# A change to a kernel

A Trainium2 kernel in raw Bass. Each change is traced through the code before it is run; then its result is given, and at the end why.

## The inputs

From the reference program:

~~~python
kernel_name = 'mk_lm_tower_d1_tok_ids768_r4_fb9ed2'
~~~

The reference program's inputs, by name, type and shape:

~~~text
x: int32 [32, 128]
mask_BS_i1_0: int32 [32, 128]
fside_BSS_graph: float32 [32, 128, 128]
L0_tok_tok_emb: float32 [30522, 192]
L0_tok_seg_emb: float32 [2, 192]
L0_tok_pos_emb: float32 [128, 192]
L0_tok_dense_w: float32 [192, 192]
L0_tok_dense_b: float32 [192]
L0_tok_ln_gamma: float32 [192]
L0_tok_ln_beta: float32 [192]
L0_attn_Wq: float32 [192, 768]
L0_attn_bq: float32 [768]
L0_attn_Wk: float32 [192, 768]
L0_attn_bk: float32 [768]
L0_attn_Wv: float32 [192, 768]
L0_attn_bv: float32 [768]
L0_attn_Wo: float32 [768, 192]
L0_attn_bo: float32 [192]
L0_ffn_Wr: float32 [8, 192]
L0_ffn_Wi: float32 [8, 768, 192]
L0_ffn_bi: float32 [8, 768]
L0_ffn_Wo: float32 [8, 192, 768]
L0_ffn_bo: float32 [8, 192]
~~~

## The kernel

This version passes the check below. Parts that the changes do not touch are left out, as marked.

~~~python
import concourse.bass as bass
from concourse import mybir
from contextlib import ExitStack
f32 = mybir.dt.float32
f32r = mybir.dt.float32r
bf16 = mybir.dt.bfloat16
i32 = mybir.dt.int32
ALU = mybir.AluOpType
ACT = mybir.ActivationFunctionType
AX = mybir.AxisListType
P = 128
B, S, D = 32, 128, 192
DC = D // 2
NH, HD = 12, 64
A = NH * HD
AC = A // P
HALF = 32
BAND = 2 * HALF + 1
NP = B // 2
SLOT = HALF + S
PITCH = NH * SLOT
HEAD_PAIRS = ((0, 4), (4, 6))
NE, F = 8, 768
FC = F // P
T = B * S
REGION = T + P
NOWHERE = NE * REGION
SLOTS = NOWHERE + P
TILES = (2 * T + NE * (P - 1)) // P
NO_TOKEN = 2 * T
STEPS = T // P
KU = 4
PARTS = 2 + 5
XROW = 256
LOWEST = -3.0e38
TERMS = ((0, 0, P), (1, 1, P), (2, 0, P), (0, 2, P), (3, 3, 97))
UP_TERMS = ((0, 0, P), (1, 1, P), (2, 0, P), (0, 2, P), (3, 3, 66))
BATCHES = ((0, 4), (4, 8), (8, 11), (11, 13), (13, 15), (15, 16))
LAST_STEP = B + 3
def ring_order():
    order = [("qk", 0, j) for j in range(6)]
    for s in range(LAST_STEP):
# ... lines 43 to 47 left out
            row = [u[0], q[0], u[1], v[0], u[2], q[1], v[1], q[2], v[2]]
        else:
            row = [u[0], q[0], u[1], q[1], u[2], v[0], q[2]]
        order += [x for x in row if x]
    return {x: i for i, x in enumerate(order)}
RING = ring_order()
RING_BANKS = 3
SEG_MADE, IDENT_MADE, PADS_MADE, EMPTY_MADE, ALL_MADE = 3, 6, 7, 9, 32
CHOICE_OPS, PLACE_OPS = 12, 8
RAW_AT = {2 * i: i for i in range(2 * NE)}
IN_STEPS = 4
CHOOSE_AT = {2 * q1 + 3: b for b, (q0, q1) in enumerate(BATCHES[:IN_STEPS])}
PLACE_AT = {2 * q1 + 5: b for b, (q0, q1) in enumerate(BATCHES[:IN_STEPS])}
SCATTER_AT = {**{n + 14: (n,) for n in range(14)}, 28: (14, 15), 29: (16, 17), 30: (18, 19), 31: (20, 21)}
def attention_block(nc, dram, shared):
    (ident, row_of, expert_of, add_after, weights_in, w_in_all, w_out, out_split, tiles_of) = shared
    out, shear, slots, x2_rows, w_up = dram["out"], dram["shear"], dram["slots"], dram["x2_rows"], dram["w_up"]
    (w_q, w_k, qk_even, xT1, xT2, tok, emb, part, aggT, h0, hg, h1, x, graph, up_raw, up_hi,
     w_v, qk_odd, score, v, prob, probT, oT, xT0, h_res, h2, x2, x2T, w_dense) = tiles_of
    ctx = ExitStack()
    with ctx:
        def sb(name, shape, dt=f32):
            return ctx.enter_context(nc.sbuf_tensor(name, shape, dt))
        def sem(name):
            return ctx.enter_context(nc.semaphore(name))
        w_split = {"q": w_q, "k": w_k, "v": w_v}
        qk_of = (qk_even, qk_odd)
        xT = (xT0, xT1, xT2)
        flat = {"q": score[:].rearrange("p k h s -> p (k h s)"), "k": v[:].rearrange("p k a -> p (k a)"),
                "v": prob[:].rearrange("p k h s -> p (k h s)")}
        w_o = sb("w_o", [P, AC, D])
        w_router = sb("w_router", [DC, 2, NE])
        seg0_pos = sb("seg0_pos", [P, D])
        seg_diff = sb("seg_diff", [P, D])
        seg0 = sb("seg0", [P, D])
        gamma = sb("gamma", [P, D])
        beta = sb("beta", [P, D])
        attn_bo = sb("attn_bo", [P, D])
        before = sb("before", [P, P], bf16)
# ... lines 87 to 153 left out
        ps_s = ctx.enter_context(nc.psum_tensor("ps_s", [P, 1024], f32))
        ps_o = ctx.enter_context(nc.psum_tensor("ps_o", [P, 1024], f32))
        ps_r = [ctx.enter_context(nc.psum_tensor(f"ps_r{k}", [P, 512], f32)) for k in range(RING_BANKS)]
        ps_m = ctx.enter_context(nc.psum_tensor("ps_m", [P, 512], f32))
# ... lines 158 to 183 left out
        band_in = [sem(f"band_in{k}") for k in range(3)]
        max_done, sub_done, exp_done, norm_done, fill_done = (
            sem("max_done"), sem("sub_done"), sem("exp_done"), sem("norm_done"), sem("fill_done"))
        oT_mm, oT_ev, attn_mm = sem("oT_mm"), sem("oT_ev"), sem("attn_mm")
        h2_done, h2_rstd, x2_done = sem("h2_done"), sem("h2_rstd"), sem("x2_done")
        out_done = [sem(f"out_done{k}") for k in range(2)]
        x2_out = [sem(f"x2_out{k}") for k in range(2)]
        x2T_mm, x2T_ev, logit_mm, logits_in = sem("x2T_mm"), sem("x2T_ev"), sem("logit_mm"), sem("logits_in")
        choice, e_gap_done, any_done, rank_mm, rank_free, placed = (
            sem("choice"), sem("e_gap_done"), sem("any_done"), sem("rank_mm"), sem("rank_free"), sem("placed"))
        raw_in, raw_hi_done, raw_lo_done, split_out = sem("raw_in"), sem("raw_hi_done"), sem("raw_lo_done"), sem("split_out")
        scattered = sem("scattered")
        out_raw, out_hi = [sem(f"out_raw{e}") for e in range(NE)], sem("out_hi")
        plan = sem("plan")
        block = ctx.enter_context(nc.Block())
        def bcast(row):
            return bass.AP(row.tensor, row.offset, [[0, P]] + list(row.ap))
        def both(row):
            return row[:].unsqueeze(1).broadcast_to([P, 2, D])
        def all_heads(stat, w=BAND):
            return stat[:].unsqueeze(2).broadcast_to([P, NH, w])
        def product_done(eng, unit):
            u = RING[unit]
            eng.wait_ge(ring_mm[u % RING_BANKS], u // RING_BANKS + 1)
        def evicted(eng, unit):
            u = RING[unit]
            eng.wait_ge(ring_ev[u % RING_BANKS], u // RING_BANKS + 1)
        def bank_of(unit):
            return ps_r[RING[unit] % RING_BANKS]
        def freed(unit):
            return ring_ev[RING[unit] % RING_BANKS]
        def chunks(t, k, w):
            return t[:].rearrange("p (c s) -> p c s", s=w)[:, 0:k, :]
        def evict_qk(copy, p, j):
            unit = ("qk", p, j)
            dst = qk_of[p % 2][:, j // 3, 2 * (j % 3):2 * (j % 3) + 2, :]
            copy(dst, chunks(bank_of(unit), 2, 2 * S)).then_inc(freed(unit), 1)
        def evict_v(copy, n, half):
            unit = ("v", n, half)
            copy(v[:, n % 4, half * (A // 2):(half + 1) * (A // 2)], bank_of(unit)[:, 0:A // 2]).then_inc(freed(unit), 1)
        def evict_turn(copy, t, u):
            unit = ("turn", t, u)
            copy(probT[:, 4 * u:4 * u + 4, :], chunks(bank_of(unit), 4, S)).then_inc(freed(unit), 1)
        @block.sync
        def _(sp):
            def load_graph(a):
                if a >= 3:
                    sp.wait_ge(agg_mm, a - 2)
                sp.dma_start(graph[:, a % 3], dram["graphT"][2 * a:2 * a + 2].rearrange("n t s -> t n s")
                             ).then_inc(graph_in[a % 3], 16)
            def write_scores(s):
                sp.wait_ge(score_ev, 2 * s + 2)
                if s >= 2:
                    sp.wait_ge(band_in[(s - 2) % 3], 16 * ((s - 2) // 3 + 1))
                sp.dma_start(shear[s % 2, 0:P * PITCH].rearrange("(n h m) -> n h m", h=NH, m=SLOT)[:, :, HALF:SLOT],
                             score[:, s % 2]).then_inc(shear_out[s % 2], 16)
            def read_band(s):
                sp.wait_ge(shear_out[s % 2], 16 * (s // 2 + 1))
                if s >= 3:
                    product_done(sp, ("turn", s - 3, 0))
                    product_done(sp, ("turn", s - 3, 1))
                    product_done(sp, ("turn", s - 3, 2))
                sp.dma_start(prob[:, s % 3, :, 0:BAND],
                             bass.AP(shear.tensor, (s % 2) * (P * PITCH + HALF), [[PITCH + 1, P], [SLOT, NH], [1, BAND]])
                             ).then_inc(band_in[s % 3], 16)
            def store_h2(q):
                sp.wait_ge(h2_done, 6 * q + 6)
                sp.dma_start(out[2 * q * S:2 * (q + 1) * S, :].rearrange("(j s) d -> s j d", j=2), h2[:, q % 2]
                             ).then_inc(out_done[q % 2], 16)
            def store_x2(q):
                sp.wait_ge(x2_done, 2 * q + 2)
                rows = x2_rows[2 * q * S:2 * (q + 1) * S, :].rearrange("(j s) d -> s j d", j=2)
                sp.dma_start(rows[:, :, 0:D], x2[:, q % 2]).then_inc(x2_out[q % 2], 16)
                sp.dma_start(rows[:, :, D:XROW], x2[:, q % 2, :, 2 * D - XROW:D]).then_inc(x2_out[q % 2], 16)
# ... lines 258 to 304 left out
            def load_out(e):
                if e == 0:
# ... lines 307 to 315 left out
                    sp.wait_ge(split_out, 16 * PARTS * NE)
                sp.dma_start(w_out[:, e, :, D:2 * D].bitcast(f32), dram["wout"][e].rearrange("(c p) n -> p c n", p=P)
                             ).then_inc(out_raw[e], 16)
            def load_up(e):
                for half in range(2):
                    product_done(sp, ("v", B - 1, half))
                sp.dma_start(w_in_all[:, e, 0:3].bitcast(f32), w_up[e, 0:3].rearrange("c p f -> p c f")
                             ).then_inc(weights_in[e], 16)
                sp.dma_start(w_in_all[0:66, e, 3].bitcast(f32), w_up[e, 3, 0:66]).then_inc(weights_in[e], 16)
            for s in range(B):
                p, odd = s // 2, s % 2
# ... lines 327 to 344 left out
                    if s - 1 in RAW_AT:
                        store_split(RAW_AT[s - 1])
            store_h2(NP - 2)
            store_x2(NP - 2)
            for e in range(2):
                load_out(e)
            load_up(0)
            for e in range(2, NE):
                load_out(e)
            store_h2(NP - 1)
            store_x2(NP - 1)
            for k in range(2):
                sp.wait_ge(out_done[k], 16 * NP // 2)
                sp.wait_ge(x2_out[k], 32 * NP // 2)
        @block.gpsimd
        def _(pool):
            made = [0]
            def make(ins):
                made[0] += 1
                ins.then_inc(made_p, 1)
                pool.wait_ge(made_p, made[0])
            def gather(n):
                a, j = n // 2, n % 2
                if a >= 3:
                    pool.wait_ge(emb_done, 2 * (a - 3) + 2)
                pool.indirect_dma_start(tok[:, a % 3, j], None, dram["tok_emb"],
                                        bass.IndirectOffsetOnAxis(ap=ids[:, n:n + 1], axis=0)).then_inc(tok_in[a % 3], 16)
            def embed(a):
                pool.wait_ge(part_done, 2 * a + 2)
                pool.tensor_tensor(part[:], part[:], both(seg0_pos), ALU.add).then_inc(emb_done, 1)
# ... lines 375 to 380 left out
            def rstd0(a):
                pool.wait_ge(h0_done, 5 * a + 5)
                pool.tensor_scalar(h_ve[:], h_mv[:, :, 1], 1e-12, None, ALU.add).then_inc(h0_rstd, 1)
                pool.wait_ge(h0_rstd, 2 * a + 1)
                pool.tensor_tensor(h_rstd[:], h_ve[:], minus_half[:], ALU.pow).then_inc(h0_rstd, 1)
            def keep(a):
                pool.wait_ge(h1_done, 2 * a + 2)
                if a >= 4:
                    pool.wait_ge(h2_done, 6 * (a - 4) + 4)
                pool.tensor_tensor(h_res[:, a % 4], h1[:, a % 2], both(attn_bo), ALU.add).then_inc(kept, 1)
            def rstd1_(a):
                pool.wait_ge(h1_stat, 4 * a + 4)
                pool.tensor_scalar(ve1[:], mv1[:, :, 1], 1e-5, None, ALU.add).then_inc(h1_rstd, 1)
                pool.wait_ge(h1_rstd, 2 * a + 1)
                pool.tensor_tensor(rstd1[:], ve1[:], minus_half[:], ALU.pow).then_inc(h1_rstd, 1)
            def subtract_max(n):
                pool.wait_ge(max_done, 2 * n + 2)
                band = prob[:, n % 3, :, 0:BAND]
                pool.tensor_tensor(band, band, all_heads(band_max0[n % 2]), ALU.subtract).then_inc(sub_done, 1)
            def low_raw(i):
                pool.wait_ge(raw_hi_done, i + 1)
                n = (P, 65)[i % 2]
                pool.tensor_tensor(up_raw[0:n].bitcast(f32r), up_raw[0:n], up_hi[0:n].bitcast(f32),
                                   ALU.subtract).then_inc(raw_lo_done, 1)
            def rstd2_(q):
                pool.wait_ge(h2_done, 6 * q + 6)
                pool.tensor_scalar(ve2[:], mv2[:, :, 1], 1e-5, None, ALU.add).then_inc(h2_rstd, 1)
                pool.wait_ge(h2_rstd, 2 * q + 1)
                pool.tensor_tensor(rstd2[:], ve2[:], minus_half[:], ALU.pow).then_inc(h2_rstd, 1)
            def scatter(n):
                b = [i for i, (q0, q1) in enumerate(BATCHES) if q0 <= n // 2 < q1][0]
                pool.wait_ge(placed, PLACE_OPS * (b + 1))
                if n == 0:
                    pool.wait_ge(empty_out, 16)
                for c in range(2):
                    pool.indirect_dma_start(slots, bass.IndirectOffsetOnAxis(ap=pos[:, c, n:n + 1], axis=0),
                                            entry[:, c, n, :], None).then_inc(scattered, 16)
            pool.wait_ge(ids_in, 16)
            for n in range(6):
# ... lines 420 to 424 left out
            make(pool.tensor_tensor(seg0_pos[:], seg0_pos[:], seg0[:], ALU.add))
            assert made[0] == SEG_MADE
            make(pool.memset(minus_half[:], -0.5))
            make(pool.memset(ident[:], 0.0))
            make(pool.affine_select(out=ident[:], in_=ident[:], compare_op=ALU.not_equal, fill=1.0, base=0,
                                    pattern=[[-1, P]], channel_multiplier=1))
            assert made[0] == IDENT_MADE
            embed(0)
            make(pool.memset(probT[:, :, 0:HALF], 0.0))
            assert made[0] == PADS_MADE
            rstd0(0)
            embed(1)
# ... lines 437 to 440 left out
            make(pool.iota(empty.bitcast(i32).rearrange("p (r c) -> p r c", c=2)[:, :, 1], pattern=[[0, SLOTS // P]],
                           base=NO_TOKEN, channel_multiplier=0))
            assert made[0] == EMPTY_MADE
            rstd0(1)
            rstd1_(1)
# ... lines 446 to 467 left out
            make(pool.tensor_copy(adds_no[:], adds_i[:]))
            assert made[0] == ALL_MADE, made[0]
            for s in range(B):
                p, odd = s // 2, s % 2
# ... lines 472 to 491 left out
                    if a < NP:
                        keep(a)
                    if s + 8 < B:
                        gather(s + 8)
                    for n in SCATTER_AT.get(s, ()):
                        scatter(n)
            rstd2_(NP - 2)
            subtract_max(B - 1)
            for n in range(22, 26):
                scatter(n)
            rstd2_(NP - 1)
            for n in range(26, B):
                scatter(n)
            pool.wait_ge(scattered, 16 * 2 * B)
        @block.scalar
        def _(act):
            def copy(dst, src):
                return act.activation(dst, src, ACT.Copy)
            def load_w(m):
                w, raw = dram["w" + m], flat[m]
                act.dma_start(raw[:, 0:A], w[0:P]).then_inc(w_in[m], 16)
                for r in (0, 64):
                    act.dma_start(raw[r:r + 64, A:2 * A], w[P:D]).then_inc(w_in[m], 16)
            def w_high(m):
                act.wait_ge(w_in[m], 48)
                copy(w_split[m][:, 0:2, :], flat[m][:, 0:2 * A].rearrange("p (c a) -> p c a", c=2)).then_inc(w_hi[m], 1)
            def bias_high(m):
                act.wait_ge(bias_in[m], 32)
                copy(w_split[m][64:97, 3, :], flat[m][64:97, 2 * A:3 * A]).then_inc(w_hi[m], 1)
            def segment(n):
                a, j = n // 2, n % 2
                if a:
                    act.wait_ge(emb_done, 2 * a)
                act.activation(part[:, j], seg_diff[:], ACT.Copy, scale=seg_f[:, n:n + 1]).then_inc(part_done, 1)
# ... lines 526 to 530 left out
            def high(a):
                act.wait_ge(xt_mm, a + 1)
                if a >= 3:
                    product_done(act, ("v", 2 * (a - 3) + 1, 0))
                    product_done(act, ("v", 2 * (a - 3) + 1, 1))
                copy(xT[a % 3][:, 0:2, :], chunks(ps_m, 2, 2 * S)).then_inc(x_hi, 1)
                copy(xT[a % 3][0:64, 3, :], ps_m[0:64, 2 * S:4 * S]).then_inc(x_hi, 1)
# ... lines 538 to 551 left out
            def fill(n):
                act.wait_ge(norm_done, 5 * n + 4)
                copy(prob[:, n % 3, :, BAND:S], all_heads(p_zero, S - BAND)).then_inc(fill_done, 1)
            def qk(p, j):
                product_done(act, ("qk", p, j))
                evict_qk(copy, p, j)
            def values(n, half):
                product_done(act, ("v", n, half))
                evict_v(copy, n, half)
            def turned(t, u):
                product_done(act, ("turn", t, u))
                evict_turn(copy, t, u)
# ... lines 564 to 574 left out
            def exp_gap(b):
                q0, q1 = BATCHES[b]
                m = 2 * (q1 - q0)
                act.wait_ge(choice, CHOICE_OPS * (b + 1))
                act.activation(e_gap[:, 0:m], gap[:, 0:m], ACT.Exp).then_inc(e_gap_done, 1)
# ... lines 580 to 584 left out
            def out_high(e):
                act.wait_ge(out_raw[e], 16)
                copy(w_out[:, e, :, 0:D], w_out[:, e, :, D:2 * D].bitcast(f32)).then_inc(out_hi, 1)
            for m in "qkv":
                load_w(m)
# ... lines 590 to 676 left out
            o_t(B - 2, 1)
            fill(B - 1)
            turned(B - 1, 0)
            turned(B - 1, 2)
            o_t(B - 1, 0)
            o_t(B - 1, 1)
            exp_gap(IN_STEPS)
            out_high(0)
            x2_t(NP - 1)
            for e in range(1, 4):
                out_high(e)
            exp_gap(IN_STEPS + 1)
            for e in range(4, NE):
                out_high(e)
        @block.vector
        def _(dve):
            def copy(dst, src):
                return dve.tensor_copy(dst, src)
            def w_low(m):
                w, raw = w_split[m], flat[m]
                dve.wait_ge(w_hi[m], 1)
                dve.tensor_tensor(w[:, 2, :], raw[:, 0:A], w[:, 0, :].bitcast(f32), ALU.subtract).then_inc(w_lo[m], 1)
                dve.tensor_tensor(w[0:64, 3, :], raw[0:64, A:2 * A], w[0:64, 1, :].bitcast(f32),
                                  ALU.subtract).then_inc(w_lo[m], 1)
            def bias_low(m):
                w, raw = w_split[m], flat[m]
                dve.wait_ge(w_hi[m], 2)
                dve.tensor_tensor(w[96:97, 3, :], raw[96:97, 2 * A:3 * A], w[96:97, 3, :].bitcast(f32),
                                  ALU.subtract).then_inc(w_lo[m], 1)
            def residual(a):
# ... lines 707 to 749 left out
            def qk(p, j):
                product_done(dve, ("qk", p, j))
                evict_qk(copy, p, j)
            def values(n, half):
                product_done(dve, ("v", n, half))
                evict_v(copy, n, half)
            def turned(t, u):
                product_done(dve, ("turn", t, u))
                evict_turn(copy, t, u)
# ... lines 759 to 802 left out
            def take_logits(q):
                dve.wait_ge(logit_mm, q + 1)
                copy(logits[:, 2 * q:2 * q + 2, :], ps_logits).then_inc(logits_in, 1)
            def choose(b):
# ... lines 807 to 809 left out
                def op(ins):
                    done[0] += 1
                    ins.then_inc(choice, 1)
                    dve.wait_ge(choice, done[0])
                def e_wide(stat):
                    return stat[:, 0:m].unsqueeze(2).broadcast_to([P, m, NE])
                order = first_is_high[:].unsqueeze(1).broadcast_to([P, m, NE])
                lg = logits[:, 2 * q0:2 * q1, :]
# ... lines 818 to 831 left out
                op(dve.tensor_tensor(gap[:, 0:m], top2[:, 0:m], top1[:, 0:m], ALU.subtract))
                assert done[0] == CHOICE_OPS * (b + 1)
            def place(b, first, rest):
                q0, q1 = BATCHES[b]
# ... lines 836 to 848 left out
                if not rest:
                    return
                op(dve.tensor_tensor(pick[:, 0, 0:m], where[:, 0:m], is_1[:, 0:m], ALU.mult), False)
                op(dve.tensor_tensor(pick[:, 1, 0:m], where[:, 0:m], is_2[:, 0:m], ALU.mult))
# ... lines 853 to 857 left out
                op(dve.tensor_tensor(entry[:, 1, 2 * q0:2 * q1, 0], entry[:, 0, 2 * q0:2 * q1, 0], e_gap[:, 0:m], ALU.mult))
                assert done[0] == PLACE_OPS * (b + 1)
            def out_low(e):
                dve.wait_ge(out_hi, e + 1)
                dve.tensor_tensor(w_out[:, e, :, D:2 * D], w_out[:, e, :, D:2 * D].bitcast(f32),
                                  w_out[:, e, :, 0:D].bitcast(f32), ALU.subtract).then_inc(out_split, 1)
            for m in "qkv":
                dve.memset(flat[m][64:P, 2 * A:3 * A], 0.0).then_inc(bias_zero, 1)
# ... lines 866 to 947 left out
            place(IN_STEPS + 1, True, True)
            planned = [0]
            def step_of(ins):
                planned[0] += 1
                ins.then_inc(plan, 1)
                dve.wait_ge(plan, planned[0])
            def per_expert(t_):
                return t_[:].unsqueeze(1).broadcast_to([P, TILES, NE])
            dve.wait_ge(rank_free, len(BATCHES))
            step_of(dve.tensor_tensor(count[:], route[:], base[:], ALU.subtract))
# ... lines 958 to 962 left out
                d = 1 << i
                step_of(dve.tensor_copy(upto[i + 1][:, 0:d], upto[i][:, 0:d]))
                step_of(dve.tensor_tensor(upto[i + 1][:, d:NE], upto[i][:, d:NE], upto[i][:, 0:NE - d], ALU.add))
            step_of(dve.tensor_scalar(jump[:], tiles[:], float(-P), float(REGION), ALU.mult, ALU.add))
            step_of(dve.tensor_tensor(passed[:], tile_no[:].unsqueeze(2).broadcast_to([P, TILES, NE]),
                                      per_expert(upto[3]), ALU.is_ge))
            step_of(dve.tensor_reduce(owner[:], passed[:], AX.X, ALU.add))
            step_of(dve.tensor_scalar(expert_of[:], owner[:], float(NE - 1), None, ALU.min))
            step_of(dve.tensor_tensor(jumps[:], passed[:], per_expert(jump), ALU.mult))
            step_of(dve.tensor_reduce(offset[:], jumps[:], AX.X, ALU.add))
            step_of(dve.tensor_tensor(row_f[:], offset[:], tile_row[:], ALU.add))
            step_of(dve.tensor_scalar(row_of[:], row_f[:], float(NOWHERE), None, ALU.min))
            step_of(dve.tensor_tensor(changed[:], owner[:, 1:TILES], owner[:, 0:TILES - 1], ALU.is_gt))
            step_of(dve.scalar_tensor_tensor(add_after[:], changed[:], 16.0, adds_no[:, 0:TILES - 1], ALU.mult, ALU.add))
        @block.tensor
        def _(pe):
            made = [0]
            def next_unit(unit):
                assert RING[unit] == made[0], (unit, RING[unit], made[0])
                made[0] += 1
                u = RING[unit]
                if u >= RING_BANKS:
                    pe.wait_ge(ring_ev[u % RING_BANKS], u // RING_BANKS)
                return ps_r[u % RING_BANKS], ring_mm[u % RING_BANKS]
            def mix(a):
                pe.wait_ge(emb_done, 2 * a + 2)
                pe.wait_ge(graph_in[a % 3], 16 * (a // 3 + 1))
                if a:
                    pe.wait_ge(x_lo, 2 * a)
                for j in range(2):
# ... lines 993 to 1003 left out
            def turn_x(a, routed=0):
                pe.wait_ge(x_done, 3 * a + 3)
                if routed:
                    pe.wait_ge(logits_in, routed)
                for i in range(4):
                    c, j = i // 2, i % 2
                    mm = pe.transpose(ps_m[:, i * S:(i + 1) * S], x[:, j, c * P:(c + 1) * P], ident[:])
                mm.then_inc(xt_mm, 1)
            def qk(p, j):
# ... lines 1013 to 1044 left out
            def turn_prob(t, u):
# ... lines 1046 to 1049 left out
                for h in range(4 * u, 4 * u + 4):
                    mm = pe.transpose(bank[:, (h % 4) * S:(h % 4 + 1) * S], prob[:, t % 3, h], ident[:])
                mm.then_inc(done, 1)
            def weigh(t, u):
                evicted(pe, ("turn", t, u))
                if u == 0:
                    evicted(pe, ("v", t, 0))
                    evicted(pe, ("v", t, 1))
                    if t:
                        pe.wait_ge(oT_ev, 2 * t - 1)
                if u == 2 and t:
                    pe.wait_ge(oT_ev, 2 * t)
                    pe.wait_ge(h2_done, 3 * t - 2)
                for h in range(4 * u, 4 * u + 4):
                    r = 64 * (h % 2)
                    mm = pe.matmul(ps_oT[r:r + 64, h // 2, :], v[:, t % 4, h * HD:(h + 1) * HD], probT[:, h, :],
                                   start=True, stop=True)
                if u:
                    mm.then_inc(oT_mm, 1)
# ... lines 1069 to 1073 left out
            def turn_x2(q, mixed, ranked_):
                pe.wait_ge(x2_done, 2 * q + 2)
                if ranked_:
                    pe.wait_ge(rank_free, ranked_)
                pe.wait_ge(h0_done, 5 * mixed - 4)
                if q:
                    pe.wait_ge(logits_in, q)
                for i in range(4):
                    j, c = i // 2, i % 2
                    mm = pe.transpose(ps_m[0:DC, i * S:(i + 1) * S], x2[:, q % 2, j, c * DC:(c + 1) * DC], ident[:])
                mm.then_inc(x2T_mm, 1)
            def router(q):
                pe.wait_ge(x2T_ev, q + 1)
                for j in range(2):
                    for c in range(2):
                        mm = pe.matmul(ps_logits[:, j], x2T[:, j, c, :], w_router[:, c, :], start=c == 0, stop=c == 1)
                mm.then_inc(logit_mm, 1)
            def rank(b, q):
                q0, q1 = BATCHES[b]
                m = 2 * (q1 - q0)
                some = is_any[b][:].rearrange("p j e -> p (j e)")
                pe.wait_ge(any_done, b + 1)
                pe.wait_ge(logits_in, min(q + 1, NP))
                pe.matmul(ps_m[:, 0:(m + 1) * NE], before[:], some, start=True, stop=False)
                for d in range(1, m + 1):
                    mm = pe.matmul(ps_m[:, d * NE:(m + 1) * NE], ones_bf[:], some[:, 0:(m + 1 - d) * NE],
                                   start=False, stop=d == m)
                mm.then_inc(rank_mm, 1)
# ... lines 1102 to 1191 left out
            turn_x2(NP - 2, NP, IN_STEPS)
            for u in range(3):
                weigh(B - 2, u)
            router(NP - 2)
            output(B - 2)
            for u in range(3):
                turn_prob(B - 1, u)
            for u in range(3):
                weigh(B - 1, u)
            output(B - 1)
            rank(IN_STEPS, NP - 2)
            turn_x2(NP - 1, NP, IN_STEPS + 1)
            router(NP - 1)
            rank(IN_STEPS + 1, NP - 1)
def expert_block(nc, dram, shared):
    ident, row_of, expert_of, add_after, weights_in, w_in, w_out, out_split = shared
    out, slots, x2_rows, w_up = dram["out"], dram["slots"], dram["x2_rows"], dram["w_up"]
    ctx = ExitStack()
    with ctx:
        def sb(name, shape, dt=f32):
            return ctx.enter_context(nc.sbuf_tensor("ffn_" + name, shape, dt))
        def sem(name):
            return ctx.enter_context(nc.semaphore("ffn_" + name))
        RING = 7
        AHEAD = 2
        GATHERED = 6
        PAIR_RING = 8
        out_b = sb("out_b", [P, NE, D])
        pair = sb("pair", [P, TILES, 2])
        x = [sb(f"x{k}", [P, XROW]) for k in range(RING)]
        xT = [sb(f"xT{k}", [P, 4, P], f32r) for k in range(3)]
        h = [sb(f"h{k}", [P, F]) for k in range(2)]
        hT_hi = sb("hT_hi", [P, FC, P], f32r)
        hT_lo = sb("hT_lo", [P, FC, P], f32r)
        y_part = sb("y_part", [P, D])
        y = sb("y", [P, D])
        yw = [sb(f"yw{k}", [P, D]) for k in range(3)]
        ps_xT = ctx.enter_context(nc.psum_tensor("ps_xT", [P, 512], f32))
        ps_h = [ctx.enter_context(nc.psum_tensor(f"ps_h{k}", [P, 1024], f32)) for k in range(2)]
        ps_hT = ctx.enter_context(nc.psum_tensor("ps_hT", [P, 1024], f32))
        ps_y = ctx.enter_context(nc.psum_tensor("ps_y", [P, 512], f32))
# ... lines 1233 to 1236 left out
        x_made = sem("x_made")
        pair_in = [sem(f"pair_in{k}") for k in range(PAIR_RING)]
        x_in = [sem(f"x_in{k}") for k in range(RING)]
        xT_mm = sem("xT_mm")
        x_hi = sem("x_hi")
        x_lo = sem("x_lo")
        h_mm = sem("h_mm")
        gelu_done = sem("gelu_done")
        hT_mm = sem("hT_mm")
        hT_high = sem("hT_high")
        hT_low = sem("hT_low")
        y_mm = sem("y_mm")
        y_done = sem("y_done")
        added = [sem(f"added{k}") for k in range(2)]
        block = ctx.enter_context(nc.Block())
        @block.sync
        def _(sp):
            def ready(e):
                sp.wait_ge(weights_in[e], 32)
                sp.wait_ge(out_split, e + 1)
                sp.sem_inc(w_ready, 1)
            def load_pair(t):
                if t >= PAIR_RING:
                    sp.wait_ge(pair_in[t % PAIR_RING], 16 * (t // PAIR_RING))
                at = sp.value_load(row_of[0:1, t:t + 1], min_val=0, max_val=NOWHERE)
                sp.dma_start(pair[:, t, :], slots[bass.ds(at, P), :]).then_inc(pair_in[t % PAIR_RING], 16)
            def load_up(e):
                sp.dma_start(w_in[:, e, 0:3].bitcast(f32), w_up[e, 0:3].rearrange("c p f -> p c f")
                             ).then_inc(weights_in[e], 16)
                sp.dma_start(w_in[0:66, e, 3].bitcast(f32), w_up[e, 3, 0:66]).then_inc(weights_in[e], 16)
            for t in range(4):
                load_pair(t)
            sp.dma_start(out_b[:], bass.AP(dram["bo"].tensor, 0, [[0, P], [D, NE], [1, D]])).then_inc(b_ready, 16)
            ready(0)
            for t in range(4, 12):
                load_pair(t)
            load_up(1)
            load_up(2)
            for t in range(12, 20):
                load_pair(t)
            ready(1)
            load_up(3)
            load_up(4)
            for t in range(20, 36):
                load_pair(t)
            ready(2)
            for e in range(5, NE):
                load_up(e)
            for t in range(36, TILES):
                load_pair(t)
            for e in range(3, NE):
                ready(e)
        @block.gpsimd
        def _(pool):
            def token(t):
                return pair[:, t, 1:2].bitcast(i32)
            def gather(t):
                k = t % RING
                pool.wait_ge(pair_in[t % PAIR_RING], 16 * (t // PAIR_RING + 1))
                if t >= RING:
                    pool.wait_ge(xT_mm, t - RING + 1)
                pool.indirect_dma_start(x[k][:], None, x2_rows, bass.IndirectOffsetOnAxis(ap=token(t), axis=0),
                                        bounds_check=T - 1, oob_is_err=False).then_inc(x_in[k], 16)
            def add(t):
                if t > 2:
                    landed = pool.value_load(add_after[0:1, t - 1:t], min_val=16, max_val=8 * TILES + 16)
                    pool.wait_ge(added[t % 2], 16 * (t // 2))
                    pool.wait_ge(added[(t - 1) % 2], landed)
                elif t:
                    pool.wait_ge(added[(t - 1) % 2], 16)
                pool.wait_ge(y_done, 3 * t + 3)
                pool.indirect_dma_start(out, bass.IndirectOffsetOnAxis(ap=token(t), axis=0), yw[t % 3][:], None,
                                        bounds_check=T - 1, oob_is_err=False, compute_op=ALU.add).then_inc(added[t % 2], 16)
            pool.wait_ge(x_made, RING)
            for t in range(GATHERED):
                gather(t)
            for t in range(TILES):
                if t + GATHERED < TILES:
                    gather(t + GATHERED)
                add(t)
            for k in range(2):
                pool.wait_ge(added[k], 16 * ((TILES + 1 - k) // 2))
        @block.scalar
        def _(act):
            def high(t):
                k = t % 3
                act.wait_ge(xT_mm, t + 1)
                if t >= 3:
                    act.wait_ge(h_mm, t - 2)
                act.activation(xT[k][:, 0:2, :], ps_xT[:, 0:2 * P].rearrange("p (c s) -> p c s", s=P),
                               ACT.Copy).then_inc(x_hi, 1)
                act.activation(xT[k][0:64, 3, :], ps_xB[0:64], ACT.Copy).then_inc(x_hi, 1)
            def gelu(t):
                act.wait_ge(h_mm, t + 1)
                if t >= 2:
                    act.wait_ge(hT_mm, 2 * t - 2)
                act.activation(h[t % 2][:], ps_h[t % 2][:, 0:F], ACT.Gelu).then_inc(gelu_done, 1)
            def h_high(t):
                for half, (c0, c1) in enumerate(((0, 4), (4, 6))):
                    act.wait_ge(hT_mm, 2 * t + half + 1)
                    if t:
                        act.wait_ge(y_mm, t)
                    act.activation(hT_hi[:, c0:c1, :], ps_hT[:, c0 * P:c1 * P].rearrange("p (c s) -> p c s", s=P),
                                   ACT.Copy).then_inc(hT_high, 1)
            for t in range(AHEAD):
                high(t)
            for t in range(TILES):
                gelu(t)
                if t + AHEAD < TILES:
                    high(t + AHEAD)
                h_high(t)
        @block.vector
        def _(dve):
            for k in range(RING):
                dve.memset(x[k][:], 0.0).then_inc(x_made, 1)
            for k in range(3):
                dve.memset(xT[k][64:66, 3, :].bitcast(f32), 1.0).then_inc(ones_made, 1)
            def low(t):
                k = t % 3
                dve.wait_ge(x_hi, 2 * t + 2)
                dve.tensor_tensor(xT[k][:, 2, :], ps_xA, xT[k][:, 0, :].bitcast(f32), ALU.subtract).then_inc(x_lo, 1)
                dve.tensor_tensor(xT[k][64:P, 1, :], ps_xB[64:P], xT[k][64:P, 1, :].bitcast(f32),
                                  ALU.subtract).then_inc(x_lo, 1)
            def h_low(t):
                for half, (c0, c1) in enumerate(((0, 4), (4, 6))):
                    dve.wait_ge(hT_high, 2 * t + half + 1)
                    dve.tensor_tensor(hT_lo[:, c0:c1, :], ps_hT[:, c0 * P:c1 * P].rearrange("p (c s) -> p c s", s=P),
                                      hT_hi[:, c0:c1, :].bitcast(f32), ALU.subtract).then_inc(hT_low, 1)
            def add_bias(t):
                e = dve.value_load(expert_of[0:1, t:t + 1], min_val=0, max_val=NE - 1)
                dve.wait_ge(y_mm, t + 1)
                dve.tensor_tensor(y_part[:], ps_y[:, D:2 * D],
                                  out_b[:, bass.ds(e, 1), :].rearrange("p o n -> p (o n)"), ALU.add).then_inc(y_done, 1)
                dve.wait_ge(y_done, 3 * t + 1)
                dve.tensor_tensor(y[:], ps_y[:, 0:D], y_part[:], ALU.add).then_inc(y_done, 1)
            def weigh(t):
                dve.wait_ge(y_done, 3 * t + 2)
                if t >= 3:
                    dve.wait_ge(added[(t - 3) % 2], 16 * ((t - 3) // 2 + 1))
                dve.tensor_scalar(yw[t % 3][:], y[:], pair[:, t, 0:1], None, ALU.mult).then_inc(y_done, 1)
            def out_low(e):
                dve.tensor_tensor(w_out[:, e, :, D:2 * D], w_out[:, e, :, D:2 * D].bitcast(f32),
                                  w_out[:, e, :, 0:D].bitcast(f32), ALU.subtract).then_inc(out_split, 1)
            for e in range(1, 5):
                out_low(e)
            for t in range(AHEAD):
                low(t)
            for e in range(5, NE):
                out_low(e)
            dve.wait_ge(b_ready, 16)
            for t in range(TILES):
                if t:
                    add_bias(t - 1)
                if t + AHEAD < TILES:
                    low(t + AHEAD)
                h_low(t)
                if t:
                    weigh(t - 1)
            add_bias(TILES - 1)
            weigh(TILES - 1)
        @block.tensor
        def _(pe):
            def turn_x(t):
                k = t % RING
                pe.wait_ge(x_in[k], 16 * (t // RING) + 16)
                if t:
                    pe.wait_ge(x_lo, 2 * (t - 1) + 2)
                pe.transpose(ps_xA, x[k][:, 0:P], ident[:])
                pe.transpose(ps_xB, x[k][:, P:XROW], ident[:]).then_inc(xT_mm, 1)
            def expert(t):
                return pe.value_load(expert_of[0:1, t:t + 1], min_val=0, max_val=NE - 1)
            def up(t, e):
                k = t % 3
                pe.wait_ge(w_ready, e + 1)
                pe.wait_ge(x_lo, 2 * t + 2)
                if t >= 2:
                    pe.wait_ge(gelu_done, t - 1)
                for c0, c1 in ((0, 512), (512, F)):
                    for i, (cx, cw, n) in enumerate(UP_TERMS):
                        mm = pe.matmul(ps_h[t % 2][:, c0:c1], xT[k][0:n, cx, :],
                                       w_in[0:n, bass.ds(e, 1), cw, c0:c1].rearrange("p o f -> p (o f)"),
                                       start=i == 0, stop=i == len(UP_TERMS) - 1)
                mm.then_inc(h_mm, 1)
            def turn_h(t):
                for half, (c0, c1) in enumerate(((0, 4), (4, 6))):
                    if half == 0:
                        pe.wait_ge(gelu_done, t + 1)
                    if t:
                        pe.wait_ge(hT_low, 2 * t - 1 + half)
                    for c in range(c0, c1):
                        mm = pe.transpose(ps_hT[:, c * P:(c + 1) * P], h[t % 2][:, c * P:(c + 1) * P], ident[:])
                    mm.then_inc(hT_mm, 1)
            def down(t, e):
                if t:
                    pe.wait_ge(y_done, 3 * (t - 1) + 2)
                for hT, done, n in ((hT_hi, hT_high, 2 * D), (hT_lo, hT_low, 256)):
                    for c in range(FC):
                        if c in (0, 4):
                            pe.wait_ge(done, 2 * t + (1 if c == 0 else 2))
                        mm = pe.matmul(ps_y[:, 0:n], hT[:, c, :],
                                       w_out[:, bass.ds(e, 1), c, 0:n].rearrange("p o n -> p (o n)"),
                                       start=c == 0 and hT is hT_hi, stop=c == FC - 1 and hT is hT_lo)
                mm.then_inc(y_mm, 1)
            pe.wait_ge(ones_made, 3)
            for t in range(AHEAD):
                turn_x(t)
            for t in range(TILES):
                if t:
                    turn_h(t - 1)
                up(t, expert(t))
                e = expert(t - 1) if t else None
                if t + AHEAD < TILES:
                    turn_x(t + AHEAD)
                if t:
                    down(t - 1, e)
            turn_h(TILES - 1)
            down(TILES - 1, expert(TILES - 1))
def tower(nc, dram):
    with ExitStack() as ctx:
        def sb(name, shape, dt=f32):
            return ctx.enter_context(nc.sbuf_tensor(name, shape, dt))
        def sem(name):
            return ctx.enter_context(nc.semaphore(name))
        ident = sb("ident", [P, P])
        row_of = sb("row_of", [P, TILES], i32)
        expert_of = sb("expert_of", [P, TILES], i32)
        weights_in = [sem(f"weights_in{e}") for e in range(NE)]
        add_after = sb("add_after", [P, TILES - 1], i32)
        out_split = sem("out_split")
        with ExitStack() as first_user:
            def first(name, shape, dt=f32):
                return first_user.enter_context(nc.sbuf_tensor(name, shape, dt))
            tiles_of = (
                first("w_q", [P, KU, A], f32r), first("w_k", [P, KU, A], f32r), first("qk_even", [P, 2, AC, 2 * S]),
                first("xT1", [P, 4, 2 * S], f32r), first("xT2", [P, 4, 2 * S], f32r), first("tok", [P, 3, 2, D]),
                first("emb", [P, 2, 2, D]), first("part", [P, 2, D]), first("aggT", [DC + 1, 2, 2, S]),
                first("h0", [P, 2, D]), first("hg", [P, 2, D]), first("h1", [P, 2, 2, D]), first("x", [P, 2, XROW]),
                first("graph", [P, 3, 2, S]), first("up_raw", [P, F]), first("up_hi", [P, F], f32r),
                first("w_v", [P, KU, A], f32r), first("qk_odd", [P, 2, AC, 2 * S]), first("score", [P, 2, NH, S]),
                first("v", [P, 4, A]), first("prob", [P, 3, NH, S]), first("probT", [P, NH, S]), first("oT", [P, AC, S]),
                first("xT0", [P, 4, 2 * S], f32r), first("h_res", [P, 4, 2, D]), first("h2", [P, 2, 2, D]),
                first("x2", [P, 2, 2, D]), first("x2T", [DC, 2, 2, S]), first("w_dense", [DC + 1, 2, D]))
        w_out = sb("w_out", [P, NE, FC, 2 * D], f32r)
        w_in_all = sb("w_in_all", [P, NE, KU, F], f32r)
        attention_block(nc, dram, (ident, row_of, expert_of, add_after, weights_in, w_in_all, w_out, out_split, tiles_of))
        expert_block(nc, dram, (ident, row_of, expert_of, add_after, weights_in, w_in_all, w_out, out_split))
def kernel(x, mask_BS_i1_0, fside_BSS_graph, L0_tok_tok_emb, L0_tok_seg_emb, L0_tok_pos_emb, L0_tok_dense_w,
           L0_tok_dense_b, L0_tok_ln_gamma, L0_tok_ln_beta, L0_attn_Wq, L0_attn_bq, L0_attn_Wk, L0_attn_bk,
           L0_attn_Wv, L0_attn_bv, L0_attn_Wo, L0_attn_bo, L0_ffn_Wr, L0_ffn_Wi, L0_ffn_bi, L0_ffn_Wo, L0_ffn_bo):
    import numpy as np
    import concourse.bacc as bacc
    from concourse import mybir as mb
    from concourse.bass_utils import run_bass_kernel_spmd
    def turned(a, *axes):
        return np.ascontiguousarray(np.transpose(np.asarray(a), axes))
    def as_is(a):
        return np.ascontiguousarray(np.asarray(a))
    arrays = {
        "ids": turned(x, 1, 0), "mask": turned(mask_BS_i1_0, 1, 0), "graphT": turned(fside_BSS_graph, 0, 2, 1),
        "tok_emb": as_is(L0_tok_tok_emb), "seg_emb": as_is(L0_tok_seg_emb), "pos_emb": as_is(L0_tok_pos_emb),
        "dense_w": as_is(L0_tok_dense_w), "dense_b": as_is(L0_tok_dense_b), "ln_gamma": as_is(L0_tok_ln_gamma),
        "ln_beta": as_is(L0_tok_ln_beta), "wq": as_is(L0_attn_Wq), "bq": as_is(L0_attn_bq), "wk": as_is(L0_attn_Wk),
        "bk": as_is(L0_attn_bk), "wv": as_is(L0_attn_Wv), "bv": as_is(L0_attn_bv), "wo": as_is(L0_attn_Wo),
        "attn_bo": as_is(L0_attn_bo), "router": turned(L0_ffn_Wr, 1, 0), "wi": turned(L0_ffn_Wi, 0, 2, 1),
        "bi": as_is(L0_ffn_bi), "wout": turned(L0_ffn_Wo, 0, 2, 1), "bo": as_is(L0_ffn_bo),
    }
    nc = bacc.Bacc("TRN2", target_bir_lowering=False, num_devices=1)
    dram = {n: nc.dram_tensor(f"in_{n}", a.shape, mb.dt.from_np(a.dtype), kind="ExternalInput").ap()
            for n, a in arrays.items()}
    dram["out"] = nc.dram_tensor("out_rows", (T, D), f32, kind="ExternalOutput").ap()
    dram["shear"] = nc.dram_tensor("shear", (2, P * PITCH + HALF), f32, kind="Internal").ap()
    dram["w_up"] = nc.dram_tensor("w_up", (NE, KU, P, F), f32, kind="Internal").ap()
    dram["slots"] = nc.dram_tensor("slots", (SLOTS, 2), f32, kind="Internal").ap()
    dram["x2_rows"] = nc.dram_tensor("x2_rows", (T, XROW), f32, kind="Internal").ap()
    tower(nc, dram)
    r = run_bass_kernel_spmd(nc, [{f"in_{n}": a for n, a in arrays.items()}], core_ids=[0])
    return r.results[0]["out_rows"].reshape(B, S, D)
~~~

## The check

Each version is built for the chip and then run in the instruction-level simulator with its race detector on. The run must end, and the outputs must be finite and agree with the reference within bounds. A version can fail by a data race, a semaphore race, a deadlock, NaN or inf, wrong values, a read of memory that it has not written, or a refusal by the build. The simulator fills memory that was never written with NaN and refuses most reads of bytes that still belong to an earlier tile. The race detector takes semaphore waits and drains, with what follows from them, as order. Queue order serves between TensorE's matmuls and transposes, except in the row-tile case below; on another engine it does not order a compute instruction's write after an earlier compute instruction's read, whatever the distance. It also counts as data races, when nothing orders them, two engines on one PSUM bank and 32-partition quadrant, reads included; two matmuls from different row tiles of one tiling mode into one bank and quadrant; and two Pool instructions in which different Q7 cores both read or both write the same 16 partitions, the cores being counted from each operand's start partition. A wait on an engine's compute instruction covers its earlier compute instructions. Most reads of SBUF or PSUM bytes last written under another tensor's name are refused, padding included.

## Change 1, to the kernel above

~~~diff
--- before.py
+++ after.py
@@ -59,7 +59,8 @@
 CHOOSE_AT = {2 * q1 + 3: b for b, (q0, q1) in enumerate(BATCHES[:IN_STEPS])}
 PLACE_AT = {2 * q1 + 5: b for b, (q0, q1) in enumerate(BATCHES[:IN_STEPS])}
 SCATTER_AT = {**{n + 14: (n,) for n in range(14)}, 28: (14, 15), 29: (16, 17), 30: (18, 19), 31: (20, 21)}
-def attention_block(nc, dram, shared):
+PLAN_OPS = 20
+def attention_part(nc, dram, shared, signals):
     (ident, row_of, expert_of, add_after, weights_in, w_in_all, w_out, out_split, tiles_of) = shared
     out, shear, slots, x2_rows, w_up = dram["out"], dram["shear"], dram["slots"], dram["x2_rows"], dram["w_up"]
     (w_q, w_k, qk_even, xT1, xT2, tok, emb, part, aggT, h0, hg, h1, x, graph, up_raw, up_hi,
@@ -69,7 +70,7 @@
         def sb(name, shape, dt=f32):
             return ctx.enter_context(nc.sbuf_tensor(name, shape, dt))
         def sem(name):
-            return ctx.enter_context(nc.semaphore(name))
+            return signals.enter_context(nc.semaphore(name))
         w_split = {"q": w_q, "k": w_k, "v": w_v}
         qk_of = (qk_even, qk_odd)
         xT = (xT0, xT1, xT2)
@@ -195,7 +196,6 @@
         scattered = sem("scattered")
         out_raw, out_hi = [sem(f"out_raw{e}") for e in range(NE)], sem("out_hi")
         plan = sem("plan")
-        block = ctx.enter_context(nc.Block())
         def bcast(row):
             return bass.AP(row.tensor, row.offset, [[0, P]] + list(row.ap))
         def both(row):
@@ -224,8 +224,7 @@
         def evict_turn(copy, t, u):
             unit = ("turn", t, u)
             copy(probT[:, 4 * u:4 * u + 4, :], chunks(bank_of(unit), 4, S)).then_inc(freed(unit), 1)
-        @block.sync
-        def _(sp):
+        def sync_part(sp):
             def load_graph(a):
                 if a >= 3:
                     sp.wait_ge(agg_mm, a - 2)
@@ -356,8 +355,7 @@
             for k in range(2):
                 sp.wait_ge(out_done[k], 16 * NP // 2)
                 sp.wait_ge(x2_out[k], 32 * NP // 2)
-        @block.gpsimd
-        def _(pool):
+        def gpsimd_part(pool):
             made = [0]
             def make(ins):
                 made[0] += 1
@@ -503,8 +501,7 @@
             for n in range(26, B):
                 scatter(n)
             pool.wait_ge(scattered, 16 * 2 * B)
-        @block.scalar
-        def _(act):
+        def scalar_part(act):
             def copy(dst, src):
                 return act.activation(dst, src, ACT.Copy)
             def load_w(m):
@@ -688,8 +685,7 @@
             exp_gap(IN_STEPS + 1)
             for e in range(4, NE):
                 out_high(e)
-        @block.vector
-        def _(dve):
+        def vector_part(dve):
             def copy(dst, src):
                 return dve.tensor_copy(dst, src)
             def w_low(m):
@@ -974,8 +970,8 @@
             step_of(dve.tensor_scalar(row_of[:], row_f[:], float(NOWHERE), None, ALU.min))
             step_of(dve.tensor_tensor(changed[:], owner[:, 1:TILES], owner[:, 0:TILES - 1], ALU.is_gt))
             step_of(dve.scalar_tensor_tensor(add_after[:], changed[:], 16.0, adds_no[:, 0:TILES - 1], ALU.mult, ALU.add))
-        @block.tensor
-        def _(pe):
+            assert planned[0] == PLAN_OPS, planned[0]
+        def tensor_part(pe):
             made = [0]
             def next_unit(unit):
                 assert RING[unit] == made[0], (unit, RING[unit], made[0])
@@ -1203,7 +1199,8 @@
             turn_x2(NP - 1, NP, IN_STEPS + 1)
             router(NP - 1)
             rank(IN_STEPS + 1, NP - 1)
-def expert_block(nc, dram, shared):
+        return plan, scattered, (sync_part, gpsimd_part, scalar_part, vector_part, tensor_part)
+def expert_part(nc, dram, shared, signals, planned, fetched):
     ident, row_of, expert_of, add_after, weights_in, w_in, w_out, out_split = shared
     out, slots, x2_rows, w_up = dram["out"], dram["slots"], dram["x2_rows"], dram["w_up"]
     ctx = ExitStack()
@@ -1211,7 +1208,7 @@
         def sb(name, shape, dt=f32):
             return ctx.enter_context(nc.sbuf_tensor("ffn_" + name, shape, dt))
         def sem(name):
-            return ctx.enter_context(nc.semaphore("ffn_" + name))
+            return signals.enter_context(nc.semaphore("ffn_" + name))
         RING = 7
         AHEAD = 2
         GATHERED = 6
@@ -1248,9 +1245,7 @@
         y_mm = sem("y_mm")
         y_done = sem("y_done")
         added = [sem(f"added{k}") for k in range(2)]
-        block = ctx.enter_context(nc.Block())
-        @block.sync
-        def _(sp):
+        def sync_part(sp):
             def ready(e):
                 sp.wait_ge(weights_in[e], 32)
                 sp.wait_ge(out_split, e + 1)
@@ -1264,6 +1259,8 @@
                 sp.dma_start(w_in[:, e, 0:3].bitcast(f32), w_up[e, 0:3].rearrange("c p f -> p c f")
                              ).then_inc(weights_in[e], 16)
                 sp.dma_start(w_in[0:66, e, 3].bitcast(f32), w_up[e, 3, 0:66]).then_inc(weights_in[e], 16)
+            sp.wait_ge(planned, PLAN_OPS)
+            sp.wait_ge(fetched, 16 * 2 * B)
             for t in range(4):
                 load_pair(t)
             sp.dma_start(out_b[:], bass.AP(dram["bo"].tensor, 0, [[0, P], [D, NE], [1, D]])).then_inc(b_ready, 16)
@@ -1286,8 +1283,7 @@
                 load_pair(t)
             for e in range(3, NE):
                 ready(e)
-        @block.gpsimd
-        def _(pool):
+        def gpsimd_part(pool):
             def token(t):
                 return pair[:, t, 1:2].bitcast(i32)
             def gather(t):
@@ -1308,6 +1304,7 @@
                 pool.indirect_dma_start(out, bass.IndirectOffsetOnAxis(ap=token(t), axis=0), yw[t % 3][:], None,
                                         bounds_check=T - 1, oob_is_err=False, compute_op=ALU.add).then_inc(added[t % 2], 16)
             pool.wait_ge(x_made, RING)
+            pool.wait_ge(planned, PLAN_OPS)
             for t in range(GATHERED):
                 gather(t)
             for t in range(TILES):
@@ -1316,8 +1313,7 @@
                 add(t)
             for k in range(2):
                 pool.wait_ge(added[k], 16 * ((TILES + 1 - k) // 2))
-        @block.scalar
-        def _(act):
+        def scalar_part(act):
             def high(t):
                 k = t % 3
                 act.wait_ge(xT_mm, t + 1)
@@ -1345,8 +1341,8 @@
                 if t + AHEAD < TILES:
                     high(t + AHEAD)
                 h_high(t)
-        @block.vector
-        def _(dve):
+        def vector_part(dve):
+            dve.wait_ge(fetched, 16 * 2 * B)
             for k in range(RING):
                 dve.memset(x[k][:], 0.0).then_inc(x_made, 1)
             for k in range(3):
@@ -1394,8 +1390,7 @@
                     weigh(t - 1)
             add_bias(TILES - 1)
             weigh(TILES - 1)
-        @block.tensor
-        def _(pe):
+        def tensor_part(pe):
             def turn_x(t):
                 k = t % RING
                 pe.wait_ge(x_in[k], 16 * (t // RING) + 16)
@@ -1451,6 +1446,7 @@
                     down(t - 1, e)
             turn_h(TILES - 1)
             down(TILES - 1, expert(TILES - 1))
+        return sync_part, gpsimd_part, scalar_part, vector_part, tensor_part
 def tower(nc, dram):
     with ExitStack() as ctx:
         def sb(name, shape, dt=f32):
@@ -1478,8 +1474,31 @@
                 first("x2", [P, 2, 2, D]), first("x2T", [DC, 2, 2, S]), first("w_dense", [DC + 1, 2, D]))
         w_out = sb("w_out", [P, NE, FC, 2 * D], f32r)
         w_in_all = sb("w_in_all", [P, NE, KU, F], f32r)
-        attention_block(nc, dram, (ident, row_of, expert_of, add_after, weights_in, w_in_all, w_out, out_split, tiles_of))
-        expert_block(nc, dram, (ident, row_of, expert_of, add_after, weights_in, w_in_all, w_out, out_split))
+        plan, scattered, attention = attention_part(
+            nc, dram, (ident, row_of, expert_of, add_after, weights_in, w_in_all, w_out, out_split, tiles_of), ctx)
+        expert = expert_part(nc, dram, (ident, row_of, expert_of, add_after, weights_in, w_in_all, w_out, out_split), ctx,
+                             plan, scattered)
+        block = ctx.enter_context(nc.Block())
+        @block.sync
+        def _(sp):
+            attention[0](sp)
+            expert[0](sp)
+        @block.gpsimd
+        def _(pool):
+            attention[1](pool)
+            expert[1](pool)
+        @block.scalar
+        def _(act):
+            attention[2](act)
+            expert[2](act)
+        @block.vector
+        def _(dve):
+            attention[3](dve)
+            expert[3](dve)
+        @block.tensor
+        def _(pe):
+            attention[4](pe)
+            expert[4](pe)
 def kernel(x, mask_BS_i1_0, fside_BSS_graph, L0_tok_tok_emb, L0_tok_seg_emb, L0_tok_pos_emb, L0_tok_dense_w,
            L0_tok_dense_b, L0_tok_ln_gamma, L0_tok_ln_beta, L0_attn_Wq, L0_attn_bq, L0_attn_Wk, L0_attn_bk,
            L0_attn_Wv, L0_attn_bv, L0_attn_Wo, L0_attn_bo, L0_ffn_Wr, L0_ffn_Wi, L0_ffn_bi, L0_ffn_Wo, L0_ffn_bo):
~~~

### Trace

1. The diff in order.
   - `PLAN_OPS = 20` is added. `attention_block` becomes `attention_part(..., signals)`.
   - Attention semaphores go on `signals` (the tower's stack). SBUF and PSUM tensors stay on the local `ctx`.
   - The attention `nc.Block()` is removed and its five bodies become functions. An assert `planned[0] == PLAN_OPS` is added. The part returns `plan`, `scattered` and the bodies.
   - `expert_part` gets the same treatment, plus `planned` and `fetched`.
   - Expert sync gains waits on `planned` 20 and `fetched` 1024. Expert gpsimd gains `planned` 20 after `x_made`. Expert vector gains `fetched` 1024 first.
   - Expert scalar and tensor gain no wait.
   - `tower` opens one Block in which each engine runs its attention body, then its expert body.

2. What leaves with the first Block: the boundary between the two bodies. Every access of the expert part that conflicts with one of the attention part must now, in this kernel, be ordered against it by semaphore waits or drains, with what follows from them, except between TensorE's matmuls and transposes, where queue order serves. Local SBUF and PSUM of attention are released when its `with ctx:` returns, so the `ffn_` tensors still take those bytes. `w_out` and `w_in_all` are common to both parts.

3. Does the assert hold? Printed `step_of` calls: `count` 1, loop over `i` 2 x 3 = 6 (`upto[3]` is the last), then `jump`, `passed`, `owner`, `expert_of`, `jumps`, `offset`, `row_f`, `row_of`, `changed`, `add_after` = 10. That is 17. Lines 958-962 hold the loop header and room for three more calls, the missing three. They are left out; nothing contradicts 20.

4. Semaphore number: both parts are now live at once, against the 256 on the core, of which some are reserved. Expert prints 8 `pair_in`, 7 `x_in`, 2 `added` and about a dozen singles. The attention list is partly left out, but its printed part is over forty. The total cannot be formed, and is unlikely to exceed what is left. Names stay apart through the `ffn_` prefix.

5. Is there a cycle? `fetched`: pool posts 2 x 32 scatters x 16 = 1024, and waits for the same number at its end. Vector then memsets `x`, 7 on `x_made`; pool goes on after `plan` 20. Sync issues `load_pair(0..3)`, pool gathers, tensor turns, scalar does `high(0)`, vector does `low(0)`. `ready(0)` needs `out_split` 1 from attention's `out_low(0)`. No engine waits for something behind itself.

6. Sync's first DMAs: `out_b` is 8*192*4 = 6144 B and lands on `w_o` (4608 B), `w_router`, `seg0_pos` and so on. Last reader of `w_o` is `output(B - 1)` on tensor, before `rank(IN_STEPS + 1, NP - 1)`. `dve.wait_ge(rank_free, len(BATCHES))` precedes the plan and depends on the last rank being evicted, so `plan` 20 covers those matmuls. This closes.

7. The expert's `x[k]` and `xT[k]` lie over attention locals such as `gamma`, `entry`, `pos`. The scatters' operands are covered by `fetched` 1024. Scalar's last local read is `exp_gap(IN_STEPS + 1)`; `place` reads its result `e_gap` and the scatters wait for `placed`. The wait inside `place` is left out, yet the passing code needs it. Tensor's reads are covered as in step 6. Vector's own plan tensors are each waited on.

8. PSUM: `turn_x(0)` writes `ps_xT` after `x_in[0]`, which comes from a gather issued after `planned` 20. Attention's PSUM readers on scalar precede `exp_gap(IN_STEPS + 1)`, since `out_high` touches only SBUF; vector's precede the plan. No bank is shared unordered.

9. DRAM: the gather reads `x2_rows`, and the add writes `out`. Sync ends attention with waits on `out_done` and `x2_out`, then issues `load_pair`; pool waits for `pair_in`. Ordered. `slots` reads follow `fetched`.

10. Now `w_out`. Attention's vector `out_low(e)` starts with `dve.wait_ge(out_hi, e + 1)`. The expert's `out_low(e)` starts directly with
    `dve.tensor_tensor(w_out[:, e, :, D:2 * D], w_out[:, e, :, D:2 * D].bitcast(f32), w_out[:, e, :, 0:D]...)`,
    with no wait on `out_hi`. Its call order is: seven and three memsets, `for e in range(1, 5): out_low(e)`, `low(0)`, `low(1)`, then `out_low(5..7)`.

11. Which scalar copies are known complete there? Scalar's tail is `exp_gap(IN_STEPS)`, `out_high(0)`, `x2_t(NP - 1)`, `out_high(1..3)`, `exp_gap(IN_STEPS + 1)`, `out_high(4..7)`. The vector's latest knowledge of scalar is that last `exp_gap`, through `e_gap_done` in `place(IN_STEPS + 1, True, True)`. A wait on an engine's compute instruction covers its earlier compute instructions, so `out_high(1..3)` are covered and `out_low(1)`, `(2)`, `(3)` are ordered.

12. e = 4: `out_high(4)` comes after the last `exp_gap`. It reads `w_out[:, 4, :, D:2 * D]`, writes `w_out[:, 4, :, 0:D]` and raises `out_hi` to 5. Could `fetched` carry it? The scatters wait for `placed` only, with no link to `out_hi` 5. Could the plan? Its printed steps are vector ops after `rank_free`; the omitted lines 958-962 have room only for three steps and the loop. Could `out_low(4)` have run in attention? `ready(7)` needs `out_split` 8 and the expert supplies 7, so attention runs just `out_low(0)`, whose wait is `out_hi` 1.

13. Nothing therefore orders scalar's write of the high half with vector's read of it, or scalar's read of the raw half with vector's write over it. Of the two engines, the load by `out_raw[4]` is known only to scalar too. The Trainium skill, in its architecture overview, says that engines run in parallel and synchronise only through semaphores; timing alone gives no order.

14. e = 5, 6, 7: `low(0)` waits for `x_hi` 2, raised by scalar's `high(0)`, which stands after `out_high(7)` in its stream. That wait covers `out_high(4..7)`, so these are ordered, but it comes after `out_low(4)`.

15. `w_in_all` and the tensor side: `load_up(1..7)` follow sync's `out_done` and `x2_out` waits and `plan`; `up` waits for `w_ready`, and `value_load` of `expert_of` follows `x_in[0]`. Both close.

16. Forecast: the run has no cycle and the other reused bytes are covered. The one place left open is `out_low(4)` on vector against `out_high(4)` on scalar, both on `w_out[:, 4]`. It is unordered on every schedule for a detector that goes by waits, and should be reported as a data race even where timing would keep the values right.

Verdict before the run: it fails with a data race (chance of passing: 7 in 100).

### Result

The version failed with a data race.

~~~text
RaceCondition: Single-core race (core 0)
READ(w_out) without proper synchronization with prior op WRITE(w_out) that updates out_raw4 to 16, but this READ only waited on out_raw4 >= 0. The prior op is SDMA packets on HWDGE queue of SP (qSPDynamicHW) engines 0,1,2,3,4,5,6,7,8,9,10,11,12,13,14,15 (#234 on engine 0).
Prior Instruction I-562 :  SP DMACopy out=[dt.float32@w_out_set+9408:[[18432, 128], [384, 6], [1, 192]]] in=[dt.float32@in_wout_set+589824:[[192, 128], [24576, 6], [1, 192]]] queue=qSPDynamicHW mode=Copy oob_is_err=True cce_op=AluOpType.bypass single_packet=False ant_dge_precooked=True  update:S[out_raw4]+=16
Current Instruction I-7954 : DVE TensorTensor out=[dt.float32r@w_out_set+9408:[[18432, 128], [384, 6], [1, 192]]] in=[dt.float32@w_out_set+9408:[[18432, 128], [384, 6], [1, 192]], dt.float32@w_out_set+9216:[[18432, 128], [384, 6], [1, 192]]] op=AluOpType.subtract  update:S[out_split]++1
~~~

## Trying a fix

Steps 10 to 13 found it. Offset 9408 is 4 * 2304 + 192, the raw half of `w_out[:, 4]`: I-562 is SP's load raising `out_raw4`, I-7954 is vector's `out_low(4)`. The repair supplies `out_hi`, whose count `e + 1` covers both scalar's copy and the load it awaited.

~~~diff
--- before.py
+++ after.py
@@ -1200,6 +1200,6 @@
             router(NP - 1)
             rank(IN_STEPS + 1, NP - 1)
-        return plan, scattered, (sync_part, gpsimd_part, scalar_part, vector_part, tensor_part)
-def expert_part(nc, dram, shared, signals, planned, fetched):
+        return plan, scattered, out_hi, (sync_part, gpsimd_part, scalar_part, vector_part, tensor_part)
+def expert_part(nc, dram, shared, signals, planned, fetched, out_hi):
     ident, row_of, expert_of, add_after, weights_in, w_in, w_out, out_split = shared
     out, slots, x2_rows, w_up = dram["out"], dram["slots"], dram["x2_rows"], dram["w_up"]
@@ -1372,4 +1372,5 @@
                 dve.tensor_scalar(yw[t % 3][:], y[:], pair[:, t, 0:1], None, ALU.mult).then_inc(y_done, 1)
             def out_low(e):
+                dve.wait_ge(out_hi, e + 1)
                 dve.tensor_tensor(w_out[:, e, :, D:2 * D], w_out[:, e, :, D:2 * D].bitcast(f32),
                                   w_out[:, e, :, 0:D].bitcast(f32), ALU.subtract).then_inc(out_split, 1)
@@ -1475,8 +1476,8 @@
         w_out = sb("w_out", [P, NE, FC, 2 * D], f32r)
         w_in_all = sb("w_in_all", [P, NE, KU, F], f32r)
-        plan, scattered, attention = attention_part(
+        plan, scattered, out_hi, attention = attention_part(
             nc, dram, (ident, row_of, expert_of, add_after, weights_in, w_in_all, w_out, out_split, tiles_of), ctx)
         expert = expert_part(nc, dram, (ident, row_of, expert_of, add_after, weights_in, w_in_all, w_out, out_split), ctx,
-                             plan, scattered)
+                             plan, scattered, out_hi)
         block = ctx.enter_context(nc.Block())
         @block.sync
~~~

Each expert `out_low(e)` now waits for `out_high(e)`, which itself waited for `out_raw[e]`, so the load, the copy and the subtraction form one chain for e = 1 to 7. Scalar raises `out_hi` to 8 before any expert work, so no cycle arises, and no semaphore or byte is added. The risk left is a second unordered access that the first race hid, most likely between reused local bytes or PSUM banks whose attention lines are left out. Chance of passing: 83 in 100.

The patched version passed the check.

The pass confirms that waiting for `out_hi` orders `out_low(4)`, with no second fault reported; the patched version was not run on a chip. It cures the fault and keeps the single Block. The waits for e = 5 to 7 add no order beyond `low(0)`. Moving e = 4 into the loop after `low` would likely also serve; it was not run. "before any expert work" holds only for scalar's own body: `attention[2](act)` precedes `expert[2](act)`, while other engines may start theirs earlier.

## Why change 1 failed

In the kernel before the change, the same lines stood behind the end of attention's own `nc.Block()`, which separated the parts. With one Block, vector goes from its plan steps and memsets straight to `out_low(1)` to `out_low(4)`, with only semaphores to order them.

The deciding rule is in the Trainium skill's architecture overview: engines synchronise only through semaphores, and unsynced access to the same memory is a real hazard. On a chip a subtract that overtakes the load or copy gives wrong low halves (not run).

The trace in hindsight. The forecast was right. Steps 10 to 13 decided it, and their deciding points hold: no wait in the expert's `out_low(e)`, `out_high(4)` after the last `exp_gap`, and, of the two engines, the load through `out_raw[4]` "known only to scalar". The message names this last pair, load against vector's read. Step 16 named only the pair with scalar's copy as left open, which is too narrow: the load that step 13 had found is unordered as well, for the same reason. Step 12 is inexact in saying that the scatters wait for `placed` only, since `scatter(0)` also waits for `empty_out`. The lines that raise `empty_out` are left out; the reported race shows that it did not order the load before vector's read.

Steps 7 and 11 rest on left-out lines of `place` for `e_gap_done`; step 3 on lines 958-962; step 4 on an estimate. The patched version's pass settles, for the checker, the doubts on the assert, cycles, semaphore number and reused SBUF and PSUM bytes.

To carry over. When two Blocks are merged into one, list every access of the second part to memory that both parts use, reused bytes included. Find what orders it after each conflicting access of the first part, by DMA or by an engine: the writes, also the reads where the second part writes, and the other pairs that the check counts as data races, such as two engines' reads in one PSUM bank and 32-partition quadrant. Where one of the two is a compute instruction's access, that is a semaphore wait or a drain, with what follows from it, or queue order between TensorE's matmuls and transposes except in the row-tile case. A wait on another engine's compute instruction covers that instruction, the earlier compute instructions of its engine and what they had waited for, but not what stands after it.
